# A change to a kernel

A Trainium2 kernel in raw Bass. Each change is traced through the code before it is run; then its result is given, and at the end why.

## The inputs

From the reference program:

~~~python
kernel_name = 'mk_perceiver_d1_seqx_r2_a373e8'
~~~

The reference program's inputs, by name, type and shape:

~~~text
x: float32 [8, 64, 512]
ctx_1024: float32 [8, 1601, 512]
mask_BxS2_if0: int32 [8, 1601]
L0_xattn_Wk: float32 [512, 512]
L0_xattn_bk: float32 [512]
L0_xattn_Wv: float32 [512, 512]
L0_xattn_bv: float32 [512]
L0_xattn_Wq: float32 [512, 512]
L0_xattn_bq: float32 [512]
L0_xattn_Woff: float32 [80, 512]
L0_xattn_boff: float32 [80]
L0_xattn_Wo: float32 [512, 512]
L0_xattn_bo: float32 [512]
L0_attn_log_A: float32 [512]
L0_attn_W_B: float32 [512, 512]
L0_attn_b_B: float32 [512]
L0_attn_W_C: float32 [512, 512]
L0_attn_b_C: float32 [512]
L0_attn_W_D: float32 [512, 512]
L0_attn_b_D: float32 [512]
L0_attn_log_dt: float32 [1]
L0_ffn_router_weight: float32 [16, 512]
L0_ffn_router_bias: float32 [16]
L0_ffn_w_gate: float32 [16, 256, 512]
L0_ffn_w_up: float32 [16, 256, 512]
L0_ffn_w_down: float32 [16, 512, 256]
~~~

## The kernel

This version passes the check below. Parts that the changes do not touch are left out, as marked.

~~~python
from contextlib import ExitStack
import numpy as np
import concourse.bass as bass
from concourse import mybir
P = 128
B, S, D, M = 8, 64, 512, 1601
T = B * S
NT = T // P
KC = D // P
H, NK = 16, 5
HD = D // H
NB = 13
DEAD = 32
E, I = 16, 256
# ... lines 15 to 18 left out
AX = mybir.AxisListType
F32 = mybir.dt.float32
F16 = mybir.dt.float16
I32 = mybir.dt.int32
C_BOFF, C_REF, C_BQ, C_BB, C_LOGA, C_DT, C_VLD, C_NEGP, C_N = 0, 2, 4, 8, 12, 16, 17, 18, 19
INPUTS = [
# ... lines 25 to 32 stand in the diff
    ("tokc", (P, 5), F32), ("wgu", (E, P, KC, 2 * I), F32), ("wdn", (E, P, 2, D), F32),
]
class Queue:
    def __init__(self, sem):
        self.sem, self.n, self.at, self.items, self.last = sem, 0, {}, [], None
    def do(self, fn, mark=None, wait=()):
        if mark:
            self.n += 1
            self.at[mark] = self.n
            self.last = mark
        self.items.append((fn, mark, wait))
def emit(q, eng, queues, dsem):
    seen = {}
    for fn, mark, wait in q.items:
        for w in wait:
            who, what = w.split(".", 1)
            sem, value = (dsem[what], 16) if who == "d" else (queues[who].sem, queues[who].at[what])
            if seen.get((who, what) if who == "d" else who, 0) < value:
                seen[(who, what) if who == "d" else who] = value
                eng.wait_ge(sem, value)
        ins = fn()
        if mark:
            ins.then_inc(q.sem, 1)
def program(nc, io, out):
    with ExitStack() as ctx:
        def sb(name, shape, dt=F32):
            return ctx.enter_context(nc.sbuf_tensor(name, shape, dt))
        def sem(name):
            return ctx.enter_context(nc.semaphore(name))
        acc_r = sb("acc_r", [P, 20480])
        kv_r = sb("kv_r", [P, 8192])
        wkv_r = sb("wkv_r", [P, 4096])
# ... lines 65 to 68 left out
        rp = sb("rp", [104, 2 * T], F16)
        bkv = sb("bkv", [P, 2 * D])
        sel = sb("sel", [104, 40], F16)
        cols = sb("cols", [P, C_N])
# ... lines 73 to 79 stand in the diff
        small = sb("small", [P, 64])
        flagi = sb("flagi", [1, 1], I32)
# ... lines 82 to 85 left out
        comb = sb("comb", [P, NT, E])
        tokc = sb("tokc", [P, 5])
        cnt = sb("cnt", [1, E], I32)
        rows8 = sb("rows8", [P, 8], I32)
        psum = ctx.enter_context(nc.psum_tensor("psum", [P, 8, 512], F32))
        def bank(i):
            return psum[:, i, :]
        acc = acc_r[:, :].rearrange("p (u c) -> p u c", c=320)
        kv = kv_r[:, :].rearrange("p (b e) -> p b e", b=B)
        wkv = wkv_r[:, :].rearrange("p (k e) -> p k e", k=KC)
        ctxt = ctx_r[:, :].rearrange("p (b k m) -> p b k m", b=B, k=KC)
        qm = qm_r[:, :].rearrange("p (t n) -> p t n", t=8)
        hat = w_r[:, :].rearrange("p (s r n) -> p s r n", s=2, r=10)
# ... lines 99 to 101 left out
            return part(base, off, 2048).rearrange("p (k n) -> p k n", k=4)
        xa, xna, xta, wq, qpt = (tile4(acc_r, 2048 * i) for i in range(5))
# ... lines 104 to 111 stand in the diff
        sm = w_r[:, 704:768]
# ... lines 113 to 119 stand in the diff
        wd = tile4(w_r, 2048)
        xn2, xt2, bu, coef, xs, xn3, xt3 = (tile4(acc_r, 2048 * i) for i in range(7))
        abar = small[:, 0:4]
        dtc = small[:, 4:5]
        rw = w_r[:, 0:KC * E].rearrange("p (k e) -> p k e", k=KC)
        xh = acc_r[:, 0:1024].bitcast(F16).rearrange("p (m d) -> p m d", m=NT)
# ... lines 126 to 134 stand in the diff
        hidt = w_r[:, 1024:1280]
        rh = w_r[:, 1280:1408].bitcast(F16).rearrange("p (m e c) -> p m e c", m=NT, e=E)
        posm = w_r[:, 1408:1472]
        selc = w_r[:, 1472:1552].rearrange("p (m e) -> p m e", m=5)
        lst = w_r[:, 1552:1556]
        pad = w_r[:, 1556:1557]
        wcol = w_r[:, 1557:1558]
        NW = 4
        wbufs = [kv_r[:, 0:3072], kv_r[:, 3072:6144], acc_r[:, 14336:17408], acc_r[:, 17408:20480]]
        rt = [acc_r[:, 4096 + 1024 * i:5120 + 1024 * i] for i in range(4)]
        Q = {k: Queue(sem("s_" + k)) for k in "vapsg"}
        V, A, PE, SP, GP = Q["v"], Q["a"], Q["p"], Q["s"], Q["g"]
        dsem = {}
        ve, ae, pe, sp, gp = nc.vector, nc.scalar, nc.tensor, nc.sync, nc.gpsimd
        s_out = sem("s_out")
        def load(name, dst, src, wait=()):
            dsem[name] = sem("d_" + name)
            SP.do(lambda: sp.dma_start(dst, src).then_inc(dsem[name], 16), wait=wait)
        auto = [0]
        def v(fn, mark=None, wait=()):
            if mark is None:
                auto[0] += 1
                mark = f"auto{auto[0]}"
            own = ("v." + V.last,) if V.last else ()
# ... lines 159 to 165 stand in the diff
        load("woff", woff, io["woff"])
        load("mask", mk[:, :, :], io["mask"])
        load("loc", loct, io["loc"].broadcast_to([104, T]))
        load("ctx0", ctxt, io["ctx"][0])
# ... lines 170 to 182 stand in the diff
            A.do(lambda: ae.activation(rstd[:, :], rstd[:, :], ACT.Sqrt), f"{tag}.sd", (f"v.{tag}.var",))
            v(lambda: ve.reciprocal(rstd[:, :], rstd[:, :]), f"{tag}.rs", (f"a.{tag}.sd",))
            for m in range(NT):
                vi(lambda m=m: ve.tensor_scalar(dst[:, m, :], src[:, m, :], st2[:, m, 0:1], rstd[:, m:m + 1],
                                                ALU.subtract, ALU.mult), f"{tag}.xn{m}", (f"v.{tag}.rs",))
        def transposed(tag, src, dst, base, wait):
            for k in range(KC):
                for m in range(NT):
                    PE.do(lambda k=k, m=m: pe.transpose(psum[:, base + k, m * P:(m + 1) * P],
                                                        src[:, m, k * P:(k + 1) * P], ident[:, :]),
# ... lines 193 to 216 stand in the diff
        for g in range(2):
            product(bank(g), lambda k, g=g: woff[:, k, g, :], lambda k: qpt[:, k, :], KC, f"off{g}",
# ... lines 219 to 225 stand in the diff
                    f"kv{j}", ("d.ctx0", "d.wkv", f"v.q{j}" if j < 4 else f"v.kv{j - 4}"))
        def kv_evac(j):
# ... lines 228 to 237 left out
        def pstep(fn, mark=None, wait=()):
            steps.append((fn, mark, wait))
# ... lines 240 to 273 left out
        pstep(lambda: ve.tensor_tensor(rp[64:104, :], t1[64:104, :], rp[64:104, :], ALU.subtract), "rp")
# ... lines 275 to 287 left out
        v(lambda: ve.tensor_scalar(flagi[0:1, :], small[0:1, 33:34], 63.5, None, ALU.is_gt), "flag")
# ... lines 289 to 323 left out
                                    qm[:, t, b * S:(b + 1) * S].unsqueeze(1).broadcast_to([P, NK, S]), ALU.mult)
        def pe_spread(n, c):
# ... lines 326 to 337 stand in the diff
                for i, fn in enumerate(fns):
                    PE.do(fn, f"g{y}" if i == 1 else None, w)
        NU = len(units)
# ... lines 341 to 353 stand in the diff
                    b = 4 * half + bb
                    vi(lambda t=t, b=b, y=y: weighed(acc[:, t * 8 + b, :], t, b, 4 + y % 4), f"g{y}",
                       (f"p.g{y}", "a.qm15"))
        g_d, g_kvp, g_kvv, g_rp, g_sp, g_hat, g_low, g_gp, g_gv, g_arr = (
            sem("g_" + n) for n in ("d", "kvp", "kvv", "rp", "sp", "hat", "low", "gp", "gv", "arr"))
        g_go = {e: sem("g_go" + e) for e in "vap"}
        g_all = [g_d, g_kvp, g_kvv, g_rp, g_sp, g_hat, g_low, g_gp, g_gv, g_arr]
        g_ini = sem("g_ini")
        def rest(eng, who, body, first=None, last=None):
            def run():
                val = eng.value_load(flagi[0:1, 0:1], min_val=0, max_val=1)
                with eng.If(val):
                    if first:
                        first()
                    with eng.Fori(1, NB) as j:
                        body(j)
                        if who != "s":
                            eng.sem_inc(g_arr, 1)
                            eng.wait_ge(g_go[who], 1)
                            eng.sem_clear(g_go[who])
                        else:
                            eng.wait_ge(g_arr, 3)
                            for s in g_all:
                                eng.sem_clear(s)
                            for s in g_go.values():
                                eng.sem_inc(s, 1)
            return run
        def rest_sp(j):
            sp.dma_start(ctx_r[:, :], io["ctx"].rearrange("j p b k m -> j p (b k m)")[bass.DynSlice(j, 1), :, :]
                         .rearrange("a p n -> (a p) n")).then_inc(g_d, 16)
            sp.dma_start(vcol[:, :], io["vld"][bass.DynSlice(j, 1), :, :].rearrange("a p n -> (a p) n")).then_inc(g_d, 16)
# ... lines 385 to 426 left out
        def rest_p(j):
# ... lines 428 to 438 left out
            for n in range(NU):
                t, half = units[n]
                for c in range(3):
# ... lines 442 to 446 left out
                    mm.then_inc(g_sp, 1)
                pe.wait_ge(g_low, 3 * n + 3)
                for bb in range(4):
# ... lines 450 to 454 left out
                    mm.then_inc(g_gp, 1)
        first_done = ("v.g63", "p.g63", "v.flag")
        SP.do(rest(sp, "s", rest_sp), wait=first_done)
        V.do(rest(ve, "v", rest_v, first=rest_v_first), wait=first_done)
        A.do(rest(ae, "a", rest_a), wait=first_done)
        PE.do(rest(pe, "p", rest_p), wait=first_done)
# ... lines 461 to 466 left out
        load("wb", wb, io["wb"], free)
# ... lines 468 to 483 stand in the diff
        v(lambda: ve.tensor_reduce(sm, qk(ex), AX.X, ALU.add), None, ("a.ex",))
        v(lambda: ve.reciprocal(rc, sm))
        v(lambda: ve.tensor_scalar(rc, rc, -0.5, None, ALU.mult))
# ... lines 487 to 513 stand in the diff
        v(lambda: ve.tensor_scalar(abar, abar, dtc, -1.0, ALU.mult, ALU.mult), "adt", ("a.dt", "a.ea"))
        A.do(lambda: ae.activation(abar, abar, ACT.Exp), "abar", ("v.adt",))
        for k in range(KC):
            v(lambda k=k: ve.tensor_copy(coef[:, k, :], abar[:, k:k + 1].broadcast_to([P, T])), None, ("a.abar",))
# ... lines 518 to 524 stand in the diff
              f"xs{m}")
# ... lines 526 to 528 left out
        for m in range(NT):
            for i in range(2 * KC):
                lhs, w, k = (xt2, wd, i) if i < KC else (xs, wc, i - KC)
                PE.do(lambda m=m, i=i, lhs=lhs, w=w, k=k: pe.matmul(
# ... lines 533 to 546 stand in the diff
        prs = s0[:, 128:144 + 80]
# ... lines 548 to 557 left out
        pr = s0[:, 128:224].rearrange("p (g j) -> p g j", j=6)
# ... lines 559 to 587 left out
        v(lambda: ve.memset(selc[:, 0, :], 0.0), None, ("p.y3", "p.bu3", "v.xs3"))
# ... lines 589 to 594 stand in the diff
        PE.do(lambda: pe.matmul(psum[:, 5, 0:E], ones[:, :], sel0, start=True, stop=True), "before")
# ... lines 596 to 598 left out
        v(lambda: ve.tensor_copy(cnt[0:1, :], psum[0:1, 5, 0:E]), "cnt")
# ... lines 600 to 604 left out
        v(lambda: ve.tensor_tensor(comb[:, :, :], m3e, wsum.unsqueeze(2).broadcast_to([P, NT, E]), ALU.mult), "comb")
# ... lines 606 to 782 stand in the diff
            emit(SP, eng, Q, dsem)
        @block.vector
        def _(eng):
            emit(V, eng, Q, dsem)
        @block.scalar
        def _(eng):
            emit(A, eng, Q, dsem)
        @block.tensor
        def _(eng):
            emit(PE, eng, Q, dsem)
        @block.gpsimd
        def _(eng):
            emit(GP, eng, Q, dsem)
def laid_out(a):
# ... lines 797 to 800 left out
    ring = np.zeros((B, NB * P, D), c.dtype)
    ring[:, 0:DEAD] = c[:, M - DEAD:]
    ring[:, DEAD + 1:M + 1] = c[:, :M - DEAD]
    ctx = ring.reshape(B, NB, P, KC, P).transpose(1, 4, 0, 3, 2)
# ... lines 805 to 812 stand in the diff
    for g in range(2):
# ... lines 814 to 826 left out
    vld = ((row != DEAD) & (row <= M)).astype(f)
    cols[:, C_VLD] = vld[0, :, 0]
    cols[:, C_NEGP] = 64 - p
# ... lines 830 to 846 stand in the diff
    wgu = np.concatenate([wg, wu], 1).transpose(0, 2, 1).reshape(E, KC, P, 2 * I).transpose(0, 2, 1, 3)
    wdn = a["L0_ffn_w_down"].transpose(0, 2, 1).reshape(E, 2, P, D).transpose(0, 2, 1, 3)
    return {
# ... lines 850 to 852 left out
        "loc": np.tile(np.arange(S), B).astype(f)[None], "sel": sel, "zsel": zsel, "bsel": bsel,
# ... lines 854 to 867 left out
    arrays, io = {}, {}
# ... lines 869 to 872 left out
        io[name] = nc.dram_tensor(f"in_{name}", shape, dt, kind="ExternalInput").ap()
# ... lines 874 to 877 left out
~~~

## The check

Each version is built for the chip and then run in the instruction-level simulator with its race detector on. The run must end, and the outputs must be finite and agree with the reference within bounds. A version can fail by a data race, a semaphore race, a deadlock, NaN or inf, wrong values, a read of memory that it has not written, or a refusal by the build. The simulator fills memory that was never written with NaN and refuses most reads of bytes that still belong to an earlier tile.

## Change 1, to the kernel above

~~~diff
--- before.py
+++ after.py
@@ -25,8 +25,8 @@
     ("x", (T, D), F32), ("ctx", (NB, P, B, KC, P), F32), ("mask", (P, B, 13), I32),
     ("wkv", (P, KC, 2 * D), F32), ("bkv", (1, 2 * D), F32), ("wq", (P, KC, D), F32),
     ("woff", (P, KC, 2, 104), F32), ("cols", (P, C_N), F32), ("loc", (1, T), F32),
-    ("sel", (104, 40), F16), ("zsel", (P, 254), F32), ("bsel", (P, 64, P), F16),
-    ("ident", (P, P), F32), ("vld", (NB, P, 1), F32), ("wo", (P, 8, D), F32),
+    ("sel", (104, 40), F16), ("zsel", (P, 2, 254), F32), ("bsel", (P, 32, P), F16),
+    ("ident", (P, P), F32), ("vld", (NB, P, 1), F32), ("wo", (P, 4, D), F32),
     ("rows", (3, D), F32), ("wb", (P, KC, D), F32), ("wc", (P, KC, D), F32),
     ("wd", (P, KC, D), F32), ("rw", (P, KC, E), F32), ("rb", (1, E), F32),
     ("low", (1, 16 + 256), F32), ("ltri", (P, P), F32), ("iota", (1, T), F16),
@@ -73,7 +73,7 @@
         ident = sb("ident", [P, P])
         mk = sb("mk", [P, B, 13], I32)
         ones = sb("ones", [P, P])
-        zsel = sb("zsel", [P, 254])
+        zsel = sb("zsel", [P, 2, 254])
         st6 = sb("st6", [P, NT, 6])
         st2 = sb("st2", [P, NT, 2])
         rstd = sb("rstd", [P, NT])
@@ -104,8 +104,8 @@
         woff = part(acc_r, 10240, KC * 208).rearrange("p (k g c) -> p k g c", k=KC, g=2)
         pos = [acc_r[0:104, 11264 + 1024 * i:12288 + 1024 * i] for i in range(4)]
         loct = acc_r[0:104, 15360:15872]
-        bsel = kv_r[:, 0:4096].bitcast(F16).rearrange("p (u c) -> p u c", c=P)
-        wo = kv_r[:, 4096:8192].rearrange("p (t n) -> p t n", t=8)
+        bsel = kv_r[:, 0:2048].bitcast(F16).rearrange("p (u c) -> p u c", c=P)
+        wo = kv_r[:, 2048:4096].rearrange("p (t n) -> p t n", t=4)
         sc = w_r[:, 0:320]
         ex = w_r[:, 320:640]
         mn = w_r[:, 640:704]
@@ -113,7 +113,7 @@
         rc = w_r[:, 768:832]
         at_hi = w_r[:, 1024:1184].bitcast(F16)
         at_lo = w_r[:, 1184:1344].bitcast(F16)
-        ctxp = wkv_r[:, :].rearrange("p (t n) -> p t n", t=8)
+        ctxp = wkv_r[:, 0:2048].rearrange("p (t n) -> p t n", t=4)
         xr = tile4(ctx_r, 0)
         rowt = ctx_r[:, 2048:2048 + 3 * D].rearrange("p (r n) -> p r n", r=3)
         wb, wc = tile4(qm_r, 0), tile4(qm_r, 2048)
@@ -126,9 +126,11 @@
         xl = acc_r[:, 1024:2048].bitcast(F16).rearrange("p (m d) -> p m d", m=NT)
         iota = acc_r[:, 2048:2304].bitcast(F16)
         picks = [acc_r[:, 2304 + 256 * i:2560 + 256 * i].bitcast(F16).rearrange("p (m s) -> p m s", m=NT)
-                 for i in range(2)]
-        xg = acc_r[:, 3072:3584]
-        ltri = acc_r[:, 3584:3712]
+                 for i in range(4)]
+        xg = acc_r[:, 3328:3840]
+        ltri = acc_r[:, 3840:3968]
+        silu0 = acc_r[:, 8192:9216]
+        hid0 = acc_r[:, 9216:10240].rearrange("p (i n) -> p i n", i=2)
         ys = [acc_r[:, 8192 + 512 * i:8704 + 512 * i] for i in range(4)]
         silu = w_r[:, 512:768]
         hid = w_r[:, 768:1024]
@@ -159,7 +161,8 @@
             V.do(fn, mark, own + tuple(wait))
         def vi(fn, mark, wait=()):
             V.do(fn, mark, wait)
-        load("x", xa, io["x"].rearrange("(m p) d -> p m d", p=P))
+        for m in range(NT):
+            load(f"xin{m}", xa[:, m, :], io["x"].rearrange("(m p) d -> p m d", p=P)[:, m, :])
         load("cols", cols[:, :], io["cols"])
         load("ident", ident[:, :], io["ident"])
         load("wq", wq, io["wq"])
@@ -170,13 +173,13 @@
         load("wkv", wkv, io["wkv"])
         load("bkv", bkv[:, :], io["bkv"].broadcast_to([P, 2 * D]))
         load("sel", sel[:, :], io["sel"])
-        load("zsel", zsel[:, :], io["zsel"])
+        load("zsel", zsel[:, :, :], io["zsel"])
         load("rb", rbt[:, :], io["rb"].broadcast_to([P, E]))
         load("low", lowt[:, :], io["low"].broadcast_to([P, 272]))
         load("tokc", tokc[:, :], io["tokc"])
-        def layernorm(tag, src, dst, wait):
-            for m in range(NT):
-                vi(lambda m=m: ve.bn_stats(st6[:, m, :], src[:, m, :]), f"{tag}.st{m}", wait)
+        def stats(tag, src, m, wait):
+            vi(lambda: ve.bn_stats(st6[:, m, :], src[:, m, :]), f"{tag}.st{m}", wait)
+        def layernorm(tag, src, dst):
             for m in range(NT):
                 vi(lambda m=m: ve.bn_aggr(st2[:, m, :], st6[:, m, :]), f"{tag}.ag{m}", (f"v.{tag}.st{m}",))
             v(lambda: ve.tensor_scalar(rstd[:, :], st2[:, :, 1], EPS, None, ALU.add), f"{tag}.var")
@@ -193,24 +196,29 @@
                           f"{tag}.t{k}" if m == NT - 1 else None,
                           (f"v.{tag}.xn{m}", "d.ident") + tuple(wait))
             for k in range(KC):
-                A.do(lambda k=k: ae.activation(dst[:, k, :], bank(base + k), ACT.Copy), f"{tag}.xt{k}",
-                     (f"p.{tag}.t{k}",))
+                if k % 2:
+                    A.do(lambda k=k: ae.activation(dst[:, k, :], bank(base + k), ACT.Copy), f"{tag}.xt{k}",
+                         (f"p.{tag}.t{k}",))
+                else:
+                    vi(lambda k=k: ve.tensor_copy(dst[:, k, :], bank(base + k)), f"{tag}.xt{k}", (f"p.{tag}.t{k}",))
         def product(banks, lhs, rhs, n, mark, wait=(), rows=P, cols_=D):
             for k in range(n):
                 PE.do(lambda k=k: pe.matmul(banks[0:rows, 0:cols_], lhs(k), rhs(k), start=(k == 0), stop=(k == n - 1)),
                       mark if k == n - 1 else None, wait if k == 0 else ())
         vi(lambda: ve.memset(ones[:, :], 1.0), "ones")
-        layernorm("l1", xa, xna, ("d.x",))
+        for m in range(NT):
+            stats("l1", xa, m, (f"d.xin{m}",))
+        layernorm("l1", xa, xna)
         transposed("l1", xna, xta, 0, ())
         vi(lambda: ve.memset(qm_r[:, :], 1.0), "qm1")
         for m in range(4):
             product(bank(4 + m), lambda k, m=m: wq[:, k, m * P:(m + 1) * P], lambda k: xta[:, k, :], KC, f"q{m}",
-                    ("d.wq", "a.l1.xt3"))
+                    ("d.wq", "a.l1.xt3", "v.l1.xt2"))
             vi(lambda m=m: ve.tensor_scalar(qpt[:, m, :], bank(4 + m), cols[:, C_BQ + m:C_BQ + m + 1], None, ALU.add),
                f"q{m}", (f"p.q{m}", "d.cols"))
         for h in range(H):
             m, i = h // 4, h % 4
-            lo = 64 * (h % 2)
+            lo = 64 * (h % 2) + 32 * (h // 2 % 2)
             A.do(lambda m=m, i=i, lo=lo, h=h: ae.activation(qm[lo:lo + 32, h // 2, :], qpt[32 * i:32 * i + 32, m, :],
                                                             ACT.Copy),
                  f"qm{h}", (f"v.q{m}", "v.qm1"))
@@ -219,7 +227,7 @@
                     ("d.woff", "v.q3"), rows=104)
         vi(lambda: ve.tensor_reduce(small[:, 8:16], mk[:, :, :], AX.X, ALU.add), "msum", ("d.mask",))
         PE.do(lambda: pe.matmul(psum[:, 2, 0:B], ones[:, :], small[:, 8:16], start=True, stop=True), "msum",
-              ("v.msum", "v.ones", "a.l1.xt2"))
+              ("v.msum", "v.ones", "v.l1.xt2"))
         def kv_proj(j):
             b, half = j // 2, j % 2
             product(bank(4 + j % 4), lambda k: ctxt[:, b, k, :], lambda k: wkv[:, k, half * D:(half + 1) * D], KC,
@@ -326,12 +334,12 @@
             t, half = units[n]
             x = 3 * n + c
             fns = spread(t, half, c, x % 2)
-            w = ("v.pos.rp", "d.sel", "v.flag") + ((f"a.hat{x - 2}",) if x >= 2 else ("a.l1.xt3",))
+            w = ("v.pos.rp", "d.sel", "v.flag") + ((f"a.hat{x - 2}",) if x >= 2 else ("a.l1.xt3", "v.l1.xt2"))
             for i, fn in enumerate(fns):
                 PE.do(fn, f"sp{x}" if i == len(fns) - 1 else None, w)
-        def pe_sample(n):
+        def pe_sample(n, bbs):
             t, half = units[n]
-            for bb in range(4):
+            for bb in bbs:
                 y = 4 * n + bb
                 w = (f"v.low{3 * n + 2}", "v.kv15") + ((f"v.g{y - 4}",) if y >= 4 else ())
                 fns = sampled(t, half, bb, n % 2, 4 + y % 4)
@@ -341,13 +349,15 @@
         for n in range(NU + 1):
             if n < NU:
                 for c in range(3):
+                    if c == 2 and n:
+                        pe_sample(n - 1, (0, 1))
                     pe_spread(n, c)
                     x = 3 * n + c
                     A.do(lambda n=n, c=c, x=x: hat_abs(n % 2, c, x % 2), f"hat{x}",
                          (f"p.sp{x}",) + ((f"p.g{4 * (n - 2) + 3}",) if n >= 2 else ("v.flag",)))
                     vi(lambda n=n, c=c: hat_low(n % 2, c), f"low{x}", (f"a.hat{x}",))
             if n >= 1:
-                pe_sample(n - 1)
+                pe_sample(n - 1, (2, 3) if n < NU else range(4))
                 t, half = units[n - 1]
                 for bb in range(4):
                     y = 4 * (n - 1) + bb
@@ -468,16 +478,23 @@
         load("wc", wc, io["wc"], free)
         load("wd", wd, io["wd"], free)
         for u in range(64):
-            PE.do(lambda u=u: pe.matmul(psum[:, 0, 0:320], zsel[:, 126 - 2 * u:254 - 2 * u], acc[:, u, :],
-                                        start=(u == 0), stop=(u == 63)), "score" if u == 63 else None,
+            PE.do(lambda u=u: pe.matmul(psum[:, 0, 0:320], zsel[:, u // 8 % 2, 126 - 2 * u:254 - 2 * u], acc[:, u, :],
+                                        start=(u == 0), stop=(u == 63)), f"score{u // 16}" if u % 16 == 15 else None,
                   ("v.rest", "d.zsel", "a.hat47"))
+        for j in range(4):
+            for base, q, who in ((0, A, ae), (64, V, ve)):
+                def join(j=j, base=base, who=who):
+                    dst = acc_r[base:base + 32, 5120 * j:5120 * j + 2560]
+                    src = acc_r[base:base + 32, 5120 * j + 2560:5120 * j + 5120]
+                    return who.tensor_copy(dst, src) if who is ve else who.activation(dst, src, ACT.Copy)
+                q.do(join, f"join{j}", (f"p.score{j}",))
         def kq(ap):
             return ap.rearrange("p (k q) -> p k q", k=NK)
         def qk(ap):
             return ap.rearrange("p (k q) -> p q k", k=NK)
         def over_k(ap):
             return ap.unsqueeze(1).broadcast_to([P, NK, S])
-        v(lambda: ve.tensor_copy(sc, psum[:, 0, 0:320]), None, ("p.score",))
+        v(lambda: ve.tensor_copy(sc, psum[:, 0, 0:320]), None, ("p.score3",))
         v(lambda: ve.tensor_reduce(mn, qk(sc), AX.X, ALU.min))
         v(lambda: ve.tensor_tensor(kq(sc), kq(sc), over_k(mn), ALU.subtract), "sc")
         A.do(lambda: ae.activation(ex, sc, ACT.Exp, scale=-0.5 / HD ** 0.5), "ex", ("v.sc",))
@@ -487,27 +504,29 @@
         v(lambda: ve.tensor_tensor(kq(ex), kq(ex), over_k(rc), ALU.mult))
         v(lambda: ve.tensor_copy(at_hi, ex), "ahi")
         v(lambda: ve.tensor_tensor(at_lo, ex, at_hi, ALU.subtract), "at")
-        for u in range(64):
+        for w in range(32):
+            u = 16 * (w // 8) + w % 8
             for i, a in enumerate((at_hi, at_lo)):
-                PE.do(lambda u=u, i=i, a=a: pe.matmul(psum[:, 4 + u % 4, 0:320], bsel[:, u, :], a, start=(i == 0),
-                                                      stop=(i == 1)), f"av{u}" if i else None,
-                      ("v.at", "d.bsel") + ((f"v.av{u - 4}",) if u >= 4 else ()))
-            vi(lambda u=u: ve.tensor_tensor(acc[:, u, :], acc[:, u, :], psum[:, 4 + u % 4, 0:320], ALU.mult),
-               f"av{u}", (f"p.av{u}",))
-            if u % 4 == 3:
-                v(lambda u=u: ve.tensor_reduce(
-                    wkv_r[:, (u - 3) * S:(u + 1) * S].rearrange("p (u q) -> p u q", u=4),
-                    acc[:, u - 3:u + 1, :].rearrange("p u (k q) -> p u q k", k=NK), AX.X, ALU.add), f"ctx{u}")
+                PE.do(lambda w=w, i=i, a=a: pe.matmul(psum[:, 4 + w % 4, 0:320], bsel[:, w, :], a, start=(i == 0),
+                                                      stop=(i == 1)), f"av{w}" if i else None,
+                      ("v.at", "d.bsel") + ((f"v.av{w - 4}",) if w >= 4 else ()))
+            vi(lambda w=w, u=u: ve.tensor_tensor(acc[:, u, :], acc[:, u, :], psum[:, 4 + w % 4, 0:320], ALU.mult),
+               f"av{w}", (f"p.av{w}", "a.join3", "v.join3"))
+            if w % 4 == 3:
+                v(lambda w=w, u=u: ve.tensor_reduce(
+                    wkv_r[:, (w - 3) * S:(w + 1) * S].rearrange("p (u q) -> p u q", u=4),
+                    acc[:, u - 3:u + 1, :].rearrange("p u (k q) -> p u q k", k=NK), AX.X, ALU.add), f"ctx{w}")
         def add_row(r, dst, wait):
             vi(lambda: ve.tensor_tensor(dst, dst, rowt[:, r, :].unsqueeze(1).broadcast_to([P, NT, D]), ALU.add),
                f"row{r}", wait)
         add_row(0, xr, ("d.x2", "d.rows"))
         for m in range(NT):
-            product(bank(m), lambda k, m=m: ctxp[:, k, m * P:(m + 1) * P], lambda k: wo[:, k, :], 8, f"o{m}",
-                    ("v.ctx63", "d.wo", "v.sc"))
+            product(bank(m), lambda k, m=m: ctxp[:, k, m * P:(m + 1) * P], lambda k: wo[:, k, :], 4, f"o{m}",
+                    ("v.ctx31", "d.wo", "v.sc"))
             v(lambda m=m: ve.tensor_tensor(xr[:, m, :], xr[:, m, :], bank(m), ALU.add), f"x1.{m}", (f"p.o{m}",))
-        layernorm("l2", xr, xn2, ("v.x1.3",))
-        transposed("l2", xn2, xt2, 4, ("v.av63",))
+            stats("l2", xr, m, (f"v.x1.{m}",))
+        layernorm("l2", xr, xn2)
+        transposed("l2", xn2, xt2, 4, ("v.av31",))
         v(lambda: None or ve.memset(small[:, 48:49], 0.0))
         A.do(lambda: ae.activation(dtc, cols[:, C_DT:C_DT + 1], ACT.Exp), "dt", ("d.cols",))
         A.do(lambda: ae.activation(abar, cols[:, C_LOGA:C_LOGA + 4], ACT.Exp), "ea", ("v.rest",))
@@ -518,7 +537,7 @@
         v(lambda: ve.memset(coef.rearrange("p k (b t) -> p k b t", b=B)[:, :, :, 0:1], 0.0), "coef")
         for m in range(4):
             product(bank(m), lambda k, m=m: wb[:, k, m * P:(m + 1) * P], lambda k: xt2[:, k, :], KC, f"bu{m}",
-                    ("a.l2.xt3", "d.wb", "v.x1.3"))
+                    ("a.l2.xt3", "v.l2.xt2", "d.wb", "v.x1.3"))
             v(lambda m=m: ve.tensor_scalar(bu[:, m, :], bank(m), cols[:, C_BB + m:C_BB + m + 1], dtc, ALU.add,
                                            ALU.mult), f"bu{m}", (f"p.bu{m}",))
             v(lambda m=m: ve.tensor_tensor_scan(xs[:, m, :], coef[:, m, :], bu[:, m, :], 0.0, ALU.mult, ALU.add),
@@ -533,14 +552,22 @@
                     bank(4 + m), lhs[:, k, m * P:(m + 1) * P], w[:, k, :], start=(i == 0), stop=(i == 7)),
                     f"y{m}" if i == 7 else None, ("d.wd", "d.wc") if i < KC else (f"v.xs{k}",))
             v(lambda m=m: ve.tensor_tensor(xr[:, m, :], xr[:, m, :], bank(4 + m), ALU.add), f"x2.{m}", (f"p.y{m}",))
-        load("rw", rw, io["rw"], ("v.at", "v.ctx63", "p.av63"))
-        layernorm("l3", xr, xn3, ("v.x2.3",))
+            stats("l3", xr, m, (f"v.x2.{m}",))
+        load("rw", rw, io["rw"], ("v.at", "v.ctx31", "p.av31"))
+        layernorm("l3", xr, xn3)
         transposed("l3", xn3, xt3, 0, ("v.bu3",))
+        load("ltri", ltri, io["ltri"], ("p.y3",))
+        load("iota", iota, io["iota"].broadcast_to([P, T]), ("p.y3",))
+        for e in range(NW):
+            w = wbufs[e % NW]
+            wait = ("p.o3", "p.av31") if e < 2 else ("v.ctx31",)
+            load(f"wgu{e}", w[:, 0:2048].rearrange("p (k n) -> p k n", k=KC), io["wgu"][e], wait)
+            load(f"wdn{e}", w[:, 2048:3072].rearrange("p (i n) -> p i n", i=2), io["wdn"][e], wait)
         for m in range(NT):
             for k in range(KC):
                 PE.do(lambda m=m, k=k: pe.matmul(psum[:, 4, m * E:(m + 1) * E], xt3[:, k, m * P:(m + 1) * P],
                                                  rw[:, k, :], start=(k == 0), stop=(k == 3)),
-                      "route" if m == 3 and k == 3 else None, ("a.l3.xt3", "d.rw", "v.x2.3"))
+                      "route" if m == 3 and k == 3 else None, ("a.l3.xt3", "v.l3.xt2", "d.rw", "v.x2.3"))
         s0, s1, s2, s3 = rt
         scr = s0[:, 0:64]
         cho = s0[:, 64:128]
@@ -589,6 +616,18 @@
         for m in range(NT):
             v(lambda m=m: ve.tensor_tensor(selc[:, m + 1, :], selc[:, m, :], m3e[:, m, :], ALU.add),
               "selc" if m == NT - 1 else None)
+        def weights(e):
+            w = wbufs[e % NW]
+            return w[:, 0:2048].rearrange("p (k n) -> p k n", k=KC), w[:, 2048:3072].rearrange("p (i n) -> p i n", i=2)
+        gu0, dn0 = weights(0)
+        for i in range(4):
+            product(bank(i), lambda k, i=i: gu0[:, k, i * P:(i + 1) * P], lambda k: xt3[:, k, :], KC, f"gu0.{i}",
+                    ("d.wgu0", "a.l3.xt3", "v.l3.xt2"))
+        A.do(lambda: ae.activation(silu0, psum[:, 0:2, :].rearrange("p a n -> p (a n)"), ACT.Silu), "si0",
+             ("p.gu0.1", "p.y3"))
+        v(lambda: ve.tensor_tensor(hid0.rearrange("p i n -> p (i n)"), silu0,
+                                   psum[:, 2:4, :].rearrange("p a n -> p (a n)"), ALU.mult), "h0",
+          ("a.si0", "p.gu0.3"))
         PE.do(lambda: pe.matmul(psum[:, 4, 64:128], ltri, msel, start=True, stop=False), None, ("v.selc", "d.ltri"))
         PE.do(lambda: pe.matmul(psum[:, 4, 64:128], ones[:, :], selc[:, 0:4, :].rearrange("p m e -> p (m e)"),
                                 start=False, stop=True))
@@ -606,177 +645,220 @@
         v(lambda: ve.memset(rh[:, :, :, 3:4], 0.0))
         v(lambda: ve.tensor_copy(rh[:, :, :, 0], tokc[:, 0:NT].unsqueeze(2).broadcast_to([P, NT, E])), None,
           ("d.tokc",))
+        for m in range(NT):
+            product(bank((6, 7, 4, 5)[m]), lambda k, m=m: hid0[:, k, m * P:(m + 1) * P], lambda k: dn0[:, k, :], 2,
+                    f"gd0.{m}", ("d.wdn0", "v.h0", "a.scr") + (("v.cnt",) if m >= 2 else ()))
+            vi(lambda m=m: ve.scalar_tensor_tensor(out=xr[:, m, :], in0=bank((6, 7, 4, 5)[m]),
+                                                   scalar=comb[:, m, 0:1], in1=xr[:, m, :], op0=ALU.mult,
+                                                   op1=ALU.add), f"x3.{m}", (f"p.gd0.{m}", "v.comb"))
         v(lambda: ve.tensor_copy(rh[:, :, :, 1], comb[:, :, :]))
         v(lambda: ve.tensor_tensor(rh[:, :, :, 2], comb[:, :, :], rh[:, :, :, 1], ALU.subtract), "rh")
-        pD, pR, pG, pY, vP, vW, vX, vH, aX, aS, aT, aY, gS = (
-            sem("t_" + n) for n in ("pd", "pr", "pg", "py", "vp", "vw", "vx", "vh", "ax", "as", "at", "ay", "gs"))
-        gdma = [[sem(f"t_gd{e}_{i}") for i in range(NT)] for e in range(E)]
-        def weights(e):
-            w = wbufs[e % NW]
-            return w[:, 0:2048].rearrange("p (k n) -> p k n", k=KC), w[:, 2048:3072].rearrange("p (i n) -> p i n", i=2)
-        def tiles(eng, own, per, head, tail):
+        NE = E - 1
+        p_slot, p_turn, p_gate, p_down, v_first, v_pick, v_list, v_xg, v_hid, a_xg, a_silu, a_turn, a_y, g_sum = (
+            sem("t_" + n) for n in ("ps", "pt", "pg", "pd", "vf", "vp", "vl", "vx", "vh", "ax", "as", "at", "ay", "gs"))
+        gdma = [[sem(f"t_gd{e}_{i}") for i in range(NT)] for e in range(NE)]
+        def tiles(eng, own, tile, empty, tail, end):
             def run():
-                n = [eng.value_load(cnt[0:1, e:e + 1], min_val=0, max_val=T) for e in range(E)]
-                head()
-                for e in range(E):
-                    per(e, 0)
+                cnts = [eng.value_load(cnt[0:1, n + 1:n + 2], min_val=0, max_val=T) for n in range(NE)]
+                def before(n, fn):
+                    if n:
+                        with eng.If(cnts[n - 1] > 0):
+                            fn()
+                def skip(n, i):
+                    for s, k, lag in own:
+                        if s is v_pick:
+                            eng.wait_ge(s, 3 * n + max(i - 1, 0))
+                        else:
+                            eng.wait_ge(s, k * (NT * n + i - (lag if i else 0)))
+                    for s, k, lag in own:
+                        eng.sem_inc(s, k * min(NT - i, 3 if s is v_pick else NT))
+                for n in range(NE):
                     def level(i):
                         if i == NT:
-                            tail(e, NT - 1)
+                            tail(n, NT - 1)
                             return
-                        with eng.If(n[e] > P * i):
-                            per(e, i)
+                        with eng.If(cnts[n] > P * i):
+                            tile(n, i, before)
                             level(i + 1)
                         with eng.Else():
-                            tail(e, i - 1)
-                            for s, k, lag in own:
-                                eng.wait_ge(s, k * (4 * e + i - lag))
-                            for s, k, lag in own:
-                                eng.sem_inc(s, k * (NT - i))
-                    level(1)
+                            if i:
+                                tail(n, i - 1)
+                            else:
+                                empty(n, before)
+                            skip(n, i)
+                    level(0)
+                before(NE, end)
             return run
         def none(*_):
             pass
-        def pe_rows(e, i):
-            pe.wait_ge(vH, 4 * e + i)
+        def pe_turn(t):
+            pe.wait_ge(v_hid, t)
             for c in range(2):
                 tr = pe.transpose(psum[:, 2, c * P:(c + 1) * P], hid[:, c * P:(c + 1) * P], ident[:, :])
-            tr.then_inc(pR, 1)
-        def pe_down(e, i, dn):
-            pe.wait_ge(aT, 4 * e + i)
+            tr.then_inc(p_turn, 1)
+        def pe_down(t, n):
+            dn = weights(n + 1)[1]
+            pe.wait_ge(dsem[f"wdn{n + 1}"], 16)
+            pe.wait_ge(a_turn, t)
             for c in range(2):
                 mm = pe.matmul(bank(4), hidt[:, c * P:(c + 1) * P], dn[:, c, :], start=(c == 0), stop=(c == 1))
-            mm.then_inc(pY, 1)
-        def pe_tile(e, i):
-            t = 4 * e + i
-            first = t == 0
-            pk = picks[i % 2]
-            pe.wait_ge(vP, t + 1)
-            pe.wait_ge(vX, t)
-            pe.wait_ge(aX, t)
-            pe.wait_ge(vW, 4 * t)
-            for m in range(NT):
-                pe.matmul(psum[:, 1, 0:4], pk[:, m, :], rh[:, m, e, :], start=(m == 0), stop=(m == NT - 1))
+            mm.then_inc(p_down, 1)
+        def pe_both(n):
+            pe_turn(NT * (n + 1))
+            pe_down(NT * (n + 1), n)
+        def pe_tile(n, i, before):
+            t = NT * n + i
+            if i:
+                pk = picks[i % 2]
+                pe.wait_ge(v_pick, 3 * n + i)
+            else:
+                pk = picks[2 + n % 2]
+                pe.wait_ge(v_first, n + 1)
+            pe.wait_ge(v_xg, t)
+            pe.wait_ge(a_xg, t)
+            pe.wait_ge(v_list, 4 * t)
             for k in range(KC):
                 for j, part_ in enumerate((xh, xl)):
                     for m in range(NT):
-                        mm = pe.matmul(psum[:, 5 * (k // 2), (k % 2) * P:(k % 2 + 1) * P], part_[:, m, k * P:(k + 1) * P], pk[:, m, :],
+                        mm = pe.matmul(psum[:, 5 * (k // 2), (k % 2) * P:(k % 2 + 1) * P],
+                                       part_[:, m, k * P:(k + 1) * P], pk[:, m, :],
                                        start=(j == 0 and m == 0), stop=(j == 1 and m == NT - 1))
-            mm.then_inc(pD, 1)
-            if not first:
-                pe_rows(e, i)
-            gu, _ = weights(e)
+                if k % 2:
+                    mm.then_inc(p_slot, 1)
+            for m in range(NT):
+                mm = pe.matmul(psum[:, 1, 0:4], pk[:, m, :], rh[:, m, n + 1, :], start=(m == 0), stop=(m == NT - 1))
+            mm.then_inc(p_slot, 1)
+            if i:
+                pe_turn(t)
+            else:
+                before(n, lambda: pe_turn(t))
+            gu, _ = weights(n + 1)
+            pe.wait_ge(dsem[f"wgu{n + 1}"], 16)
+            pe.wait_ge(a_xg, t + 1)
+            for k in range(KC):
+                if k == 2:
+                    pe.wait_ge(v_xg, t + 1)
+                mm = pe.matmul(bank(3), xg[:, k * P:(k + 1) * P], gu[:, k, :], start=(k == 0), stop=(k == KC - 1))
+            mm.then_inc(p_gate, 1)
+            if i:
+                pe_down(t, n)
+            else:
+                before(n, lambda: pe_down(t, n - 1))
+        def pick(dst, n, i):
+            for m in range(NT):
+                c = m * E + n + 1
+                op = ve.tensor_scalar(dst[:, m, :], iota[:, i * P:(i + 1) * P], posm[:, c:c + 1], None, ALU.is_equal)
+            return op
+        def pick_first(n):
+            if n < NE:
+                ve.wait_ge(v_first, n)
+                pick(picks[2 + n % 2], n, 0).then_inc(v_first, 1)
+        def v_tile(n, i, before):
+            t = NT * n + i
+            if i:
+                ve.wait_ge(p_slot, 3 * (t - 1))
+                ve.wait_ge(v_pick, 3 * n + i - 1)
+                pick(picks[i % 2], n, i).then_inc(v_pick, 1)
+            ve.wait_ge(p_slot, 3 * t + 2)
+            ve.wait_ge(p_gate, t)
+            ve.tensor_copy(xg[:, 256:512], psum[:, 5, 0:256]).then_inc(v_xg, 1)
+            ve.wait_ge(g_sum, max(NT * (n - 1), 0))
+            ve.wait_ge(p_slot, 3 * t + 3)
+            ve.tensor_copy(lst, psum[:, 1, 0:4]).then_inc(v_list, 1)
+            ve.wait_ge(v_list, 4 * t + 1)
+            ve.tensor_tensor(wcol, lst[:, 1:2], lst[:, 2:3], ALU.add).then_inc(v_list, 1)
+            ve.tensor_scalar(pad, lst[:, 0:1], 0.0, tokc[:, 4:5], ALU.is_equal, ALU.mult).then_inc(v_list, 1)
+            ve.wait_ge(v_list, 4 * t + 3)
+            j = 4 * (n % 2) + i
+            ve.scalar_tensor_tensor(out=rows8[:, j:j + 1], in0=lst[:, 0:1], scalar=-1.0, in1=pad, op0=ALU.add,
+                                    op1=ALU.add).then_inc(v_list, 1)
             if i == 0:
-                pe.wait_ge(dsem[f"wgu{e}"], 16)
-            pe.wait_ge(vX, t + 1)
-            pe.wait_ge(aX, t + 1)
-            for k in range(KC):
-                mm = pe.matmul(bank(3), xg[:, k * P:(k + 1) * P], gu[:, k, :], start=(k == 0), stop=(k == KC - 1))
-            mm.then_inc(pG, 1)
-            if not first:
-                before = e if i else e - 1
-                pe.wait_ge(dsem[f"wdn{before}"], 16)
-                pe_down(e, i, weights(before)[1])
-        def pe_end():
-            pe_rows(E, 0)
-            pe.wait_ge(dsem[f"wdn{E - 1}"], 16)
-            pe_down(E, 0, weights(E - 1)[1])
-        def v_tile(e, i):
-            t = 4 * e + i
-            pk = picks[i % 2]
-            ve.wait_ge(pD, max(t - 1, 0) if i else t)
-            for m in range(NT):
-                op = ve.tensor_scalar(pk[:, m, :], iota[:, i * P:(i + 1) * P], posm[:, m * E + e:m * E + e + 1], None,
-                                      ALU.is_equal)
-            op.then_inc(vP, 1)
-            ve.wait_ge(pD, t + 1)
-            ve.wait_ge(pG, t)
-            ve.tensor_copy(xg[:, 256:512], psum[:, 5, 0:256]).then_inc(vX, 1)
-            ve.wait_ge(gS, max(4 * (e - 1), 0))
-            ve.tensor_copy(lst, psum[:, 1, 0:4]).then_inc(vW, 1)
-            ve.wait_ge(vW, 4 * t + 1)
-            ve.tensor_scalar(pad, lst[:, 0:1], 0.0, tokc[:, 4:5], ALU.is_equal, ALU.mult).then_inc(vW, 1)
-            ve.tensor_tensor(wcol, lst[:, 1:2], lst[:, 2:3], ALU.add).then_inc(vW, 1)
-            ve.wait_ge(vW, 4 * t + 3)
-            j = 4 * (e % 2) + i
-            ve.scalar_tensor_tensor(out=rows8[:, j:j + 1], in0=lst[:, 0:1], scalar=-1.0, in1=pad, op0=ALU.add,
-                                    op1=ALU.add).then_inc(vW, 1)
-            ve.wait_ge(aS, t + 1)
-            ve.wait_ge(pR, t)
+                pick_first(n + 1)
+            ve.wait_ge(a_silu, t + 1)
+            ve.wait_ge(p_turn, t)
             ve.scalar_tensor_tensor(out=hid, in0=silu, scalar=wcol, in1=psum[:, 3, 256:512], op0=ALU.mult,
-                                    op1=ALU.mult).then_inc(vH, 1)
-        def a_rows(e, i):
-            ae.wait_ge(pR, 4 * e + i)
-            ae.activation(hidt, psum[:, 2, 0:256], ACT.Copy).then_inc(aT, 1)
-        def a_down(e, i, y, ready):
-            ae.wait_ge(pY, 4 * e + i)
-            ae.wait_ge(gS, ready)
-            ae.activation(y, bank(4), ACT.Copy).then_inc(aY, 1)
-        def a_before(e, i):
+                                    op1=ALU.mult).then_inc(v_hid, 1)
+        def v_empty(n, before):
+            ve.wait_ge(p_slot, 3 * NT * n)
+            pick_first(n + 1)
+        def a_turned(t):
+            ae.wait_ge(p_turn, t)
+            ae.activation(hidt, psum[:, 2, 0:256], ACT.Copy).then_inc(a_turn, 1)
+        def a_down(n, i):
+            ae.wait_ge(p_down, NT * n + i)
             if i == 0:
-                a_down(e, i, ys[2 + (e - 1) % 2], max(4 * (e - 2), 0))
+                y, ready = ys[2 + (n - 1) % 2], max(NT * (n - 2), 0)
             else:
-                a_down(e, i, ys[(i - 1) % 2], 4 * e if i <= 2 else 4 * e + i - 2)
-        def a_tile(e, i):
-            t = 4 * e + i
-            ae.wait_ge(pD, t + 1)
-            ae.wait_ge(pG, t)
-            ae.activation(xg[:, 0:256], psum[:, 0, 0:256], ACT.Copy).then_inc(aX, 1)
-            if t:
-                a_rows(e, i)
-            ae.wait_ge(pG, t + 1)
-            ae.wait_ge(vH, t)
-            ae.activation(silu, psum[:, 3, 0:256], ACT.Silu).then_inc(aS, 1)
-            if t:
-                a_before(e, i)
-        def a_end():
-            a_rows(E, 0)
-            a_before(E, 0)
-        def g_scatter(y, e, i):
-            j = 4 * (e % 2) + i
+                y, ready = ys[(i - 1) % 2], NT * n if i <= 2 else NT * n + i - 2
+            ae.wait_ge(g_sum, ready)
+            ae.activation(y, bank(4), ACT.Copy).then_inc(a_y, 1)
+        def a_both(n):
+            a_turned(NT * (n + 1))
+            a_down(n + 1, 0)
+        def a_tile(n, i, before):
+            t = NT * n + i
+            ae.wait_ge(p_slot, 3 * t + 1)
+            ae.wait_ge(p_gate, t)
+            ae.activation(xg[:, 0:256], psum[:, 0, 0:256], ACT.Copy).then_inc(a_xg, 1)
+            if i:
+                a_turned(t)
+            else:
+                before(n, lambda: a_turned(t))
+            ae.wait_ge(p_gate, t + 1)
+            ae.wait_ge(v_hid, t)
+            ae.activation(silu, psum[:, 3, 0:256], ACT.Silu).then_inc(a_silu, 1)
+            if i:
+                a_down(n, i)
+            else:
+                before(n, lambda: a_down(n, 0))
+        def g_scatter(y, n, i):
+            j = 4 * (n % 2) + i
             gp.indirect_dma_start(out, bass.IndirectOffsetOnAxis(rows8[:, j:j + 1].bitcast(mybir.dt.uint32), 0), y,
                                   None, bounds_check=T + P - 1, oob_is_err=True,
-                                  compute_op=ALU.add).then_inc(gdma[e][i], 16)
-            gp.wait_ge(gdma[e][i], 16)
-            gp.sem_inc(gS, 1)
-        def g_tile(e, i):
+                                  compute_op=ALU.add).then_inc(gdma[n][i], 16)
+            gp.wait_ge(gdma[n][i], 16)
+            gp.sem_inc(g_sum, 1)
+        def g_tile(n, i, before):
             if i:
-                gp.wait_ge(aY, 4 * e + i)
-                gp.wait_ge(vW, 4 * (4 * e + i))
-                g_scatter(ys[(i - 1) % 2], e, i - 1)
-        def g_tail(e, last):
-            gp.wait_ge(aY, 4 * (e + 1))
-            gp.wait_ge(vW, 4 * (4 * e + last + 1))
-            g_scatter(ys[2 + e % 2], e, last)
+                gp.wait_ge(a_y, NT * n + i)
+                gp.wait_ge(v_list, 4 * (NT * n + i))
+                g_scatter(ys[(i - 1) % 2], n, i - 1)
+        def g_tail(n, last):
+            gp.wait_ge(a_y, NT * (n + 1))
+            gp.wait_ge(v_list, 4 * (NT * n + last + 1))
+            g_scatter(ys[2 + n % 2], n, last)
         for m in range(NT):
             SP.do(lambda m=m: sp.dma_start(out.rearrange("(m p) d -> p m d", p=P)[:, m, :], xr[:, m, :])
-                  .then_inc(s_out, 16), wait=(f"v.x2.{m}",))
+                  .then_inc(s_out, 16), wait=(f"v.x3.{m}",))
         SP.do(lambda: sp.dma_start(out.rearrange("(m p) d -> p m d", p=P)[:, NT, :], xr[:, 0, :])
               .then_inc(s_out, 16))
-        load("ltri", ltri, io["ltri"], ("p.y3",))
-        load("iota", iota, io["iota"].broadcast_to([P, T]), ("p.y3",))
-        for e in range(E):
+        for e in range(NW, E):
             w = wbufs[e % NW]
-            wait = () if e >= NW else (("p.o3", "p.av63") if e < 2 else ("v.ctx63",))
-            if e >= NW:
-                SP.do(lambda e=e: sp.wait_ge(pY, 4 * (e - NW + 1)))
-            load(f"wgu{e}", w[:, 0:2048].rearrange("p (k n) -> p k n", k=KC), io["wgu"][e], wait)
-            load(f"wdn{e}", w[:, 2048:3072].rearrange("p (i n) -> p i n", i=2), io["wdn"][e], wait)
+            if e == NW:
+                ready = ("p.gd0.3",)
+            else:
+                ready = ()
+                SP.do(lambda e=e: sp.wait_ge(p_down, NT * (e - NW)), wait=(f"d.wgu{e - NW}", f"d.wdn{e - NW}"))
+            load(f"wgu{e}", w[:, 0:2048].rearrange("p (k n) -> p k n", k=KC), io["wgu"][e], ready)
+            load(f"wdn{e}", w[:, 2048:3072].rearrange("p (i n) -> p i n", i=2), io["wdn"][e], ready)
         A.do(lambda: ae.activation(xh.rearrange("p m d -> p (m d)"), xn3.rearrange("p m d -> p (m d)"), ACT.Copy),
              "xh", ("v.l3.xn3", "p.y3"))
         v(lambda: ve.tensor_tensor(xl.rearrange("p m d -> p (m d)"), xn3.rearrange("p m d -> p (m d)"),
                                    xh.rearrange("p m d -> p (m d)"), ALU.subtract), "xl", ("a.xh", "p.y3"))
-        V.do(tiles(ve, [(vP, 1, 0), (vW, 4, 0), (vX, 1, 0), (vH, 1, 0)], v_tile, none, none),
-             wait=("v.xl", "d.iota"))
-        A.do(tiles(ae, [(aX, 1, 0), (aS, 1, 0), (aT, 1, 1), (aY, 1, 1)], a_tile, none, none), wait=("v.cnt", "a.xh", "v.xl"))
-        A.do(a_end)
-        PE.do(tiles(pe, [(pD, 1, 0), (pG, 1, 0), (pR, 1, 1), (pY, 1, 1)], pe_tile, none, none),
-              wait=("v.xl", "a.xh", "v.cnt"))
-        PE.do(pe_end)
+        vi(lambda: pick(picks[2], 0, 0), "pick0", ("d.iota", "v.rh"))
+        V.do(lambda: ve.sem_inc(v_first, 1), wait=("v.pick0",))
+        V.do(tiles(ve, [(v_pick, 1, 0), (v_list, 4, 0), (v_xg, 1, 0), (v_hid, 1, 0)], v_tile, v_empty, none, none))
+        A.do(tiles(ae, [(a_xg, 1, 0), (a_silu, 1, 0), (a_turn, 1, 1), (a_y, 1, 1)], a_tile,
+                   lambda n, before: before(n, lambda: a_both(n - 1)), none, lambda: a_both(NE - 1)),
+             wait=("v.pick0", "v.xl"))
+        PE.do(tiles(pe, [(p_slot, 3, 0), (p_gate, 1, 0), (p_turn, 1, 1), (p_down, 1, 1)], pe_tile,
+                    lambda n, before: before(n, lambda: pe_both(n - 1)), none, lambda: pe_both(NE - 1)),
+              wait=("v.pick0", "v.xl", "v.x3.3"))
         GP.do(lambda: gp.wait_ge(s_out, 16 * (NT + 1)))
-        GP.do(tiles(gp, [(gS, 1, 0)], g_tile, none, g_tail), wait=("v.cnt",))
+        GP.do(tiles(gp, [(g_sum, 1, 0)], g_tile, none, g_tail, none), wait=("v.cnt",))
         SP.do(lambda: sp.wait_ge(s_out, 16 * (NT + 1)))
-        SP.do(lambda: sp.wait_ge(gS, 4 * E))
+        SP.do(lambda: sp.wait_ge(g_sum, NT * NE))
+        SP.do(lambda: None, wait=[f"d.{w}{e}" for e in range(E - NW, E) for w in ("wgu", "wdn")])
         block = ctx.enter_context(nc.Block())
         @block.sync
         def _(eng):
@@ -805,8 +887,12 @@
     mask = np.zeros((B, P * 13), a["mask_BxS2_if0"].dtype)
     mask[:, :M] = a["mask_BxS2_if0"]
     wk, wv = a["L0_xattn_Wk"], a["L0_xattn_Wv"]
-    wkv = np.stack([wk.reshape(H, HD, D), wv.reshape(H, HD, D)], 1).reshape(2 * D, D)
-    bkv = np.stack([a["L0_xattn_bk"].reshape(H, HD), a["L0_xattn_bv"].reshape(H, HD)], 1).reshape(1, 2 * D)
+    order = np.stack([np.arange(D).reshape(H, HD), D + np.arange(D).reshape(H, HD)], 1)
+    odd = np.arange(H) // 2 % 2 == 1
+    order[odd] = order[odd][:, ::-1]
+    order = order.ravel()
+    wkv = np.concatenate([wk, wv])[order]
+    bkv = np.concatenate([a["L0_xattn_bk"], a["L0_xattn_bv"]])[order][None]
     woff = np.zeros((2, 104, D), f)
     boff = np.zeros((2, 104), f)
     ref = np.zeros((2, 104), f)
@@ -830,17 +916,18 @@
     sel = np.zeros((104, 40), np.float16)
     sel[np.arange(40), np.arange(40)] = 1
     sel[64 + np.arange(40), np.arange(40)] = 1
-    zsel = np.zeros((P, 254), f)
-    zsel[0:32, 126] = 1
-    zsel[64:96, 127] = 1
-    bsel = np.zeros((P, 64, P), np.float16)
-    for u in range(64):
-        bsel[2 * u, u, 32:64] = 1
-        bsel[2 * u + 1, u, 96:128] = 1
-    wo = np.zeros((P, 8, D), f)
-    wot = a["L0_xattn_Wo"].T.reshape(8, 2, HD, D)
-    wo[32:64] = wot[:, 0].transpose(1, 0, 2)
-    wo[96:128] = wot[:, 1].transpose(1, 0, 2)
+    zsel = np.zeros((P, 2, 254), f)
+    for o in range(2):
+        zsel[32 * o:32 * o + 32, o, 126] = 1
+        zsel[64 + 32 * o:96 + 32 * o, o, 127] = 1
+    bsel = np.zeros((P, 32, P), np.float16)
+    wo = np.zeros((P, 4, D), f)
+    wot = a["L0_xattn_Wo"].T.reshape(4, 4, HD, D)
+    for i, at in enumerate((32, 96, 0, 64)):
+        wo[at:at + 32] = wot[:, i].transpose(1, 0, 2)
+        for w in range(32):
+            u = 16 * (w // 8) + w % 8 + 8 * (i // 2)
+            bsel[2 * u + i % 2, w, at:at + 32] = 1
     low4 = (np.arange(4)[None, :] < np.arange(4)[:, None]).astype(f)
     low16 = (np.arange(16)[None, :] < np.arange(16)[:, None]).astype(f)
     wg, wu = a["L0_ffn_w_gate"], a["L0_ffn_w_up"]
~~~

### Trace

1. Hunks in order.
- Inputs and buffers: `zsel` becomes `[P, 2, 254]`, `bsel` 32 blocks, `wo` 4 blocks; `bsel`, `wo` and `ctxp` views shrink.
- Tail views: four `picks`, moved `xg` and `ltri`, new `silu0` and `hid0` in `acc_r`.
- `x` becomes four loads; `stats` is split from `layernorm`; even transposed blocks are evacuated on the Vector engine.
- `qm` offset `lo` changes; the `pe_sample` calls are interleaved with the spreads.
- Scores use parity selectors; `join` copies are new; attention-value products fall from 64 to 32.
- Expert 0 becomes dense (banks 0–7); the other 15 experts get a rewritten tile protocol.
- Host arrays: `order`, `zsel`, `bsel`, `wo`.

2. Views. `bsel` takes 2048 fp32 columns = 4096 fp16 = 32·128. `wo` takes 4·512 = 2048. `picks` run 2304 to 3328, `xg` 3328–3840, `ltri` 3840–3968: disjoint and below `rt` at 4096. `zsel` grows by 1016 bytes a partition; the whole sum cannot be formed because several allocations are left out. Semaphores: three more `xin` loads, one more `t_` name, four fewer `gdma`, so the total is unchanged.

3. Split evacuation. Does a bank get overwritten before the Vector copy? Query products wait on `"a.l1.xt3", "v.l1.xt2"`; `off` comes later on the same queue and waits `v.q3`; `msum` into bank 2 waits `v.l1.xt2`. For l2, `bu` waits both before banks 4–7 are reused by `y`. For l3, both routing and `gu0` wait both. Closed.

4. Head layout. For h=2, t=1, `lo` = 32; for h=3, `lo` = 96. `order[odd][:, ::-1]` swaps key and value exactly for h//2 odd, so keys sit at 32:64 and 96:128 there, matching `qm`. The bias uses the same order. Unit u = 8t+b gives `u // 8 % 2` = t%2, matching `zsel`. For u=63 the slice is 0:128, in range.

5. Interleaved sampling. Could it deadlock? At n=1, `pe_sample(0, (0, 1))` waits `v.low2`, queued before. At n=2, y=4 waits `v.g0`, queued on Vector in iteration 1. `low8` waits `hat8`, then `sp8`, which follows those samples; no wait points forward. At n=16 all four run, ending with `g63`. Hat halves differ by `n % 2`, and the hat of n waits the last sample of n−2. Closed.

6. Joins. Column 5120j is unit 16j, and 2560 columns are 8 units. Values of an odd t lie at 0:32 and 64:96, and move onto the spent keys of the even t. Each copy waits `p.score{j}`, which marks u=16j+15, so both halves have been read. Every `av` waits `"a.join3", "v.join3"`. At w=8, u=16; at w=31, u=55; row `2 * u + i % 2` with u+8 for i≥2 agrees with the joined partitions. `wo` block i is head 4j+i, placed at the same `at`. Context columns end at 32·64 = 2048. Correct.

7. Layernorm stats. `stats("l2", xr, m, ...)` waits `v.x1.m`; the l3 one waits `v.x2.m`. Aggregation waits its own statistic. Closed.

8. Dense expert 0. `wgu0` overwrites `bsel` and `wo` after `p.o3` and `p.av31`. Gate goes to banks 0–1, up to 2–3. `silu0` at 8192 lies over `xs`, whose last reader is y3; the activation waits `p.y3`. `h0` waits `a.si0` and `p.gu0.3`, and has one PSUM input, as the Trainium skill's PSUM page demands. `gd0` uses banks 6, 7, then 4, 5 after `v.cnt`. Is the rank in bank 4 read before `cnt`? That reader is in lines left out, as is the origin of `a.scr`; no fault is shown. The scaled add waits `v.comb`, and each output DMA waits `v.x3.m`. The Pool waits for all five output DMAs before accumulating, so the dense term is kept.

9. Counters in the sparse tiles, one expert with c tiles. `p_turn`: tile 0 completes the previous expert's pending one, then c−1, then skip adds 4−c; total 3, with the fourth when the next expert starts. For c=0, `pe_both` finishes the previous one, skip waits 4n and adds 4. The `p_down`, `a_turn` and `a_y` counts are the same. For c=4 no skip runs, and `before(NE, end)` closes the last expert. `v_pick` skips 3, 3, 2, 1 for i=0..3, totalling 3 each expert. `p_slot` gets increments at k=1, k=3 and the list, three a tile, agreeing with `3 * t + 3`.

10. Picks. The first value of `v_first` comes after `v.pick0`. In tile (n,0) the next pick is written after `p_slot` reaches 3t+3, so the slot's reader n−1 is finished. In an empty expert `wait_ge(p_slot, 3 * NT * n)` gives the same. For i=3, `picks[1]` was used by i=1; the wait 3(t−1) covers t−2. For i=1, the prior user is the previous expert's i=3, also t−2. Closed.

11. PSUM reuse. Banks 0, 5 and 1 are rewritten after `a_xg`, `v_xg` and `v_list` reach t, t, 4t. Bank 3 is rewritten after `pe_turn` waits `v_hid`; with an empty predecessor that wait was made in `pe_both`. Bank 4 is rewritten after `a_turn` ≥ t, and that activation follows the previous bank-4 read on ScalarE, whose queue the Trainium skill's TensorE page calls strict FIFO. First tile: PE waits `v.x3.3`, covering h0 and gd0. Closed.

12. Output slots and weights. `ys[2 + (n-1) % 2]` waits `NT * (n - 2)` scatters, covering n−3. `rows8` waits `NT * (n - 1)`, covering n−2. Load 4 waits `p.gd0.3`; load 5 waits `p_down` ≥ 4, the completion of expert 1, plus its own loads in case it was skipped. Load 15 waits 44, expert 11. The pending down of expert e−4 runs during expert e−3, already loaded: no cycle. The last SP item waits the last eight loads.

13. Control flow. `before(NE, end)` with `none` emits an If with no body on Vector and Pool. Nothing printed makes that illegal. The nested If inside the tile closes before the outer Else, and `level(i + 1)` stays last in its body.

14. Weighing. No printed line breaks ordering, layout or counts. The riskiest new access is `gd0` into banks 4 and 5, closed by `v.cnt` as far as shown; the next is the join, closed by `p.score{j}` and `a.join3`. The forecast is a pass, with residual risk in the unprinted routing lines and the empty If.

Verdict before the run: it passes the check (chance of passing: 73 in 100).

### Result

The version passed the check.

## Why change 1 passed

A near version failed with a data race:

~~~text
RaceCondition: Single-core race (core 0)
WRITE(kv_r) without proper synchronization with prior op WRITE(kv_r) that updates d_wgu5 to 16, but this WRITE only waited on d_wgu5 >= 0. Both are SDMA packets (numbered per (queue, engine) ring, over the whole run, in the order their producers registered them): prior is packets on HWDGE queue of SP (qSPDynamicHW) engines 0,1,2,3,4,5,6,7,8,9,10,11,12,13,14,15 (#43 on engine 0); current is packets on HWDGE queue of SP (qSPDynamicHW) engines 0,1,2,3,4,5,6,7,8,9,10,11,12,13,14,15 (#51 on engine 0): same ring (engine 0), but no packet from #43 up to (not including) #51 carries DMB or WB, and a bi [cut]
[cut]
~~~

From that version to this one:

~~~diff
--- before.py
+++ after.py
@@ -752,4 +752,5 @@
         def pick_first(n):
             if n < NE:
+                ve.wait_ge(v_first, n)
                 pick(picks[2 + n % 2], n, 0).then_inc(v_first, 1)
         def v_tile(n, i, before):
@@ -757,4 +758,5 @@
             if i:
                 ve.wait_ge(p_slot, 3 * (t - 1))
+                ve.wait_ge(v_pick, 3 * n + i - 1)
                 pick(picks[i % 2], n, i).then_inc(v_pick, 1)
             ve.wait_ge(p_slot, 3 * t + 2)
@@ -837,5 +839,5 @@
             else:
                 ready = ()
-                SP.do(lambda e=e: sp.wait_ge(p_down, NT * (e - NW)))
+                SP.do(lambda e=e: sp.wait_ge(p_down, NT * (e - NW)), wait=(f"d.wgu{e - NW}", f"d.wdn{e - NW}"))
             load(f"wgu{e}", w[:, 0:2048].rearrange("p (k n) -> p k n", k=KC), io["wgu"][e], ready)
             load(f"wdn{e}", w[:, 2048:3072].rearrange("p (i n) -> p i n", i=2), io["wdn"][e], ready)
@@ -857,4 +859,5 @@
         SP.do(lambda: sp.wait_ge(s_out, 16 * (NT + 1)))
         SP.do(lambda: sp.wait_ge(g_sum, NT * NE))
+        SP.do(lambda: None, wait=[f"d.{w}{e}" for e in range(E - NW, E) for w in ("wgu", "wdn")])
         block = ctx.enter_context(nc.Block())
         @block.sync
~~~

The easiest place to break was the reload of the expert weight slots. Before the change, `per(e, 0)` ran for every expert, so the tensor queue always executed `pe.wait_ge(dsem[f"wgu{e}"], 16)`. Now `level(0)` puts that wait inside `with eng.If(cnts[n] > P * i)`. An expert with no tokens skips it, and `skip` still raises `p_down`. `sp.wait_ge(p_down, NT * (e - NW))` then shows only that the slot has no remaining reader, not that its earlier load has landed.

The added `wait=(f"d.wgu{e - NW}", f"d.wdn{e - NW}")` supplies the missing order on the issuing queue. The near version lacked it. Its message reports a write of `kv_r` after the write that raises `d_wgu5` to 16, having waited only on `d_wgu5 >= 0`. The later write is likely `wgu9`, since both use `wbufs[1]`; the gap from #43 to #51 matches the eight loads from `wgu5` to `wgu9` if each load takes one number. Likely expert 5 was empty in that run.

The deciding rule is in the message and in the Trainium skill's DMA page: one queue does not order the landing of two DMAs; the full completion semaphore does. How the near version would fare on a chip is not run.

The trace in hindsight. The deciding step is 12: it names the wait on the earlier expert's "own loads in case it was skipped", which is exactly what the near version lacked. Recounted: load 5 waits 4, load 15 waits 44 (expert 11), and the last item covers eight loads. Steps 9 and 10 also recount correctly: `v_pick` totals 3 an expert, and `picks[1]`, for i=1 and i=3, was last used at t−2.

No step's conclusion proves false, but one detail of step 8 does: `wgu0` overwrites only `bsel`, while `wo` is overwritten by `wdn0` and `wgu1`, which have the same waits. Step 8 left the bank 4 rank read and `a.scr` to omitted lines. Step 13 leaned on silence about an If with no body. The result settles both for the build and the simulator, not for the chip.

To carry over. When work on a buffer becomes skippable at run time, check that the reload of that buffer is still ordered after the earlier load's completion, for instance by a wait on that load's own completion semaphore, because a reader's counter raised by a skip path that has not waited for the load does not show that the load landed.
